# A change to a kernel

A Trainium2 kernel in raw Bass. Each change is traced through the code before it is run; then its result is given, and at the end why.

## The inputs

From the reference program:

~~~python
kernel_name = 'mk_vit_tower_postln_d1_tok_img768_r4_d5e3ba'
~~~

The reference program's inputs, by name, type and shape:

~~~text
x: float32 [64, 3, 96, 96]
L0_tok_W: float32 [192, 768]
L0_tok_b: float32 [192]
L0_attn_w_qkv: float32 [192, 576]
L0_attn_w_proj: float32 [192, 192]
L0_attn_b_proj: float32 [192]
L0_attn_temperature: float32 [12, 1, 1]
L0_ffn_input_ids: int32 [1, 512]
L0_ffn_gate_w: float32 [192, 8]
L0_ffn_gate_bias: float32 [8]
L0_ffn_w1: float32 [8, 192, 768]
L0_ffn_w2: float32 [8, 768, 192]
L0_ffn_w3: float32 [8, 192, 768]
L0_ffn_w1s: float32 [192, 768]
L0_ffn_w2s: float32 [768, 192]
L0_ffn_w3s: float32 [192, 768]
~~~

## The kernel

This version passes the check below. Parts that the changes do not touch are left out, as marked.

~~~python
from contextlib import ExitStack
import numpy as np
import concourse.bass as bass
from concourse import mybir
ALU = mybir.AluOpType
ACT = mybir.ActivationFunctionType
AX = mybir.AxisListType
F32 = mybir.dt.float32
F16 = mybir.dt.float16
I32 = mybir.dt.int32
IMAGES, CHAN, SIDE, PATCH = 64, 3, 96, 16
GRID = SIDE // PATCH
N = GRID * GRID
TOKENS = IMAGES * N
D_IN = CHAN * PATCH * PATCH
C = 192
# ... lines 17 to 22 left out
ROWS = HH * N
G = 8
GT = G * N
GROUPS = IMAGES // G
TM = 96
GTILES = GT // TM
E, I = 8, 768
IC = I // 128
XT = 128
SHT = TOKENS // XT
RTILES = (2 * TOKENS + E * (XT - 1)) // XT
ALLT = SHT + RTILES
SH1 = 12
SCALE = HD ** -0.5
EPS = 1e-5
# ... lines 38 to 40 left out
C1 = 128
C2 = C - C1
UPW = 2 * I
DNW = IC * C
STW = 2 * UPW + DNW
TAIL, MAIN, DOWN = 0, UPW, 2 * UPW
MAIN_LO, DOWN_LO = STW, STW + UPW
WF = STW + UPW + DNW
XS = 1024.0
HS = 256.0
WS = 2.0 ** 14
SILU_S, CLIP_HI, CLIP_LO, H_S, Y_S = range(5)
# ... lines 53 to 58 stand in the diff
        out[name] = (at, at + width)
        at += width
    return out, at
PAR, PAR_W = _columns([
    ("wtok", KI * C), ("wq", 2 * 2 * RT), ("wk", 2 * 2 * RT), ("wv", 2 * C), ("wproj", 2 * C),
# ... lines 64 to 70 stand in the diff
        return ctx.enter_context(nc.sbuf_tensor(name, shape, dt))
    def sem(name):
        return ctx.enter_context(nc.semaphore(name))
    with ctx:
        W16 = sb("W16", [128, (E + 1) * WF], F16)
        stage = sb("stage", [128, STW])
        par = sb("par", [128, PAR_W])
        con = sb("con", [128, CON_W])
# ... lines 79 to 84 left out
        sct = sb("sct", [128, NSC, RTILES])
        ones = sb("ones", [128, 128])
        mhalf = sb("mhalf", [128, 3 * E])
        phalf = sb("phalf", [TM, GTILES * E])
        rl = sb("rl", [TM, 12, GTILES * E])
        rtop = sb("rtop", [TM, 2, GTILES])
        rout = sb("rout", [TM, GTILES, 3, E])
        ones16 = sb("ones16", [128, XT], F16)
        before16 = sb("before16", [128, XT], F16)
# ... lines 94 to 99 stand in the diff
        frs = sb("frs", [128, SHT])
        A_SIZES = [("xin", (128, KI, GT)), ("hT", (HC, 2, G, 64)), ("qblk", (RT, 2, G, ROWS)), ("kT", (RT, 2, GT)),
                   ("h0b", (HC, 2, GT)), ("vv", (128, 4, C)), ("S0", (ROWS, 16, 64)), ("S1", (ROWS, 16, 64)),
                   ("PT0", (128, 2, TRIPLES * ROWS)), ("PT1", (128, 2, TRIPLES * ROWS)), ("oT", (RT, 2, GT)),
                   ("tmask", (ROWS, 2, 2, N)), ("h1T", (HC, GTILES, 2, TM)), ("smax", (ROWS, 2, 16)),
                   ("ssum", (ROWS, 2, 16)), ("h1g", (TM, GTILES, C)), ("stats", (TM, GTILES, 6)),
# ... lines 106 to 112 stand in the diff
            names = [f"d{i}" for i in range(len(shape))]
# ... lines 114 to 121 stand in the diff
            A[name] = view(arena[0:shape[0], at:at + n], shape[1:])
            at += n
        xin, hT, qblk, kT, h0b, vv, oT, tmask, h1T = (A[n] for n in ("xin", "hT", "qblk", "kT", "h0b", "vv", "oT",
                                                                     "tmask", "h1T"))
        S, PT = [A["S0"], A["S1"]], [A["PT0"], A["PT1"]]
        smax, ssum, h1g, stats, mv, veps, rstd, ntemp = (A[n] for n in ("smax", "ssum", "h1g", "stats", "mv", "veps",
                                                                        "rstd", "ntemp"))
        def over(name, offset, shape, dt=F32):
            n = int(np.prod(shape)) * (2 if dt == F16 else 4) // 4
            v = arena[:, a_at[name] + offset:a_at[name] + offset + n]
            return view(v.bitcast(F16) if dt == F16 else v, shape)
        xt = over("xin", 0, (2, 2 * C1))
        xT16 = over("xin", 4 * C1, (2, 2, 2, XT), F16)
        sg = over("hT", 0, (I,))
        up = over("qblk", 0, (I,))
# ... lines 137 to 147 stand in the diff
        R3 = routing(0, SHT, 3, E)
        own_at = 3 * SE
        small_at = 9 * SE
        assert small_at + 3 * RTILES + 2 * SHT + 5 * E <= PAR["btok"][0] and RTILES * E <= 3 * SE
        bank = [ctx.enter_context(nc.psum_tensor(f"bank{i}", [128, 512], F32)) for i in range(8)]
        wtotal = bank[5][:, 500:501]
        wtotal_last = bank[6][:, 256:257]
# ... lines 155 to 157 left out
        def K(name):
            a, b = CON[name]
            return con[:, a:b]
# ... lines 161 to 164 left out
        wproj = P("wproj").rearrange("p (t n) -> p t n", t=2)
        wgate = P("wgate").rearrange("p (c n) -> p c n", c=2)
        ident = K("ident")
# ... lines 168 to 173 stand in the diff
        s_h0b = sem("h0b_ready")
        s_qk = sem("qk_done")
        s_q = sem("q_ready")
# ... lines 177 to 210 left out
        s_wlo = sem("weights_lo")
# ... lines 212 to 218 left out
        s_route = sem("routing_chain")
        s_both = sem("both_choices")
        s_cnt = sem("counts_done")
# ... lines 222 to 228 stand in the diff
        s_xT = sem("x_lo")
        s_ud = sem("up_done")
        s_sg = sem("silu_ready")
# ... lines 232 to 234 left out
        s_hhi = sem("h_hi")
        s_hlo = sem("h_lo")
        s_yd = sem("y_done")
# ... lines 238 to 250 stand in the diff
            eng.wait_ge(s_par, 32)
# ... lines 252 to 257 stand in the diff
                lo += 1
            if (hi - lo) // 2 > 0:
                with eng.Fori(0, (hi - lo) // 2) as it:
                    body(it * 2 + lo, 0)
                    body(it * 2 + (lo + 1), 1)
            if (hi - lo) % 2:
                body(hi - 1, 0)
# ... lines 265 to 275 stand in the diff
            def load_group(g):
                sp.dma_start(xin, xT[:, :, bass.ds(g * GT, GT)].rearrange("c p n -> p c n")).then_inc(s_xin, 16)
            def load_main(e):
                sp.dma_start(stage[:, MAIN:STW], w_all[bass.ds(e, 1), :, MAIN:STW]
                             .rearrange("o p n -> p (o n)")).then_inc(s_win[0], 16)
            def load_tail(e):
                sp.dma_start(stage[:, TAIL:MAIN], w_all[bass.ds(e, 1), :, TAIL:MAIN]
# ... lines 283 to 289 stand in the diff
                sp.dma_start(xbuf[bass.ds(g * GT, GT), :].rearrange("(t p) n -> p t n", p=TM),
                             h1g).then_inc(s_h1o, 16)
            def store_choice(g):
                sp.wait_ge(s_rc, g + 1)
                sp.dma_start(rbuf[bass.ds(g * GT, GT), :].rearrange("(t p) n -> p t n", p=TM),
                             rout[:, :, :, :].rearrange("p t w e -> p t (w e)")).then_inc(s_rco, 16)
            sp.dma_start(par[:, :], params).then_inc(s_par, 16)
            load_group(0)
            sp.dma_start(con[:, :], consts).then_inc(s_par, 16)
            load_main(0)
# ... lines 300 to 306 stand in the diff
                    sp.wait_ge(s_tok, g * 2 + 4)
                    load_group(g + 2)
                wait_apart(sp, s_wlo, g * 2 + 1)
                load_main(g + 1)
                if tail:
                    wait_apart(sp, s_wlo, g * 2 + 2)
# ... lines 313 to 316 left out
                if store:
                    store_group(g)
            group(0, choice=False)
# ... lines 320 to 343 stand in the diff
            sp.wait_ge(s_lgr, GROUPS)
# ... lines 345 to 377 stand in the diff
                def wait():
                    if mt == 0:
                        pe.wait_ge(s_xin, g * 16 + 16)
# ... lines 381 to 401 left out
            def values(g):
                pe.wait_ge(s_q, g * 2 + 2)
                for half in range(2):
                    for pair in range(2):
                        at = half * 4 + pair * 2
# ... lines 407 to 411 left out
            def scores(g, h, between=None):
# ... lines 413 to 416 left out
                for tp in range(2):
                    for b in range(4):
                        for j in range(2):
                            im, at = h * 4 + b, (tp * 4 + b) * N
# ... lines 421 to 430 left out
            def probsT(g, h):
                wait_apart(pe, s_pn, g * 2 + h + 1)
                for pair in range(2):
                    for j in range(2):
                        for tp in range(2):
                            at = ((j * 2 + tp) * 2 + pair) * 2
# ... lines 437 to 440 left out
            def heads(g, h):
# ... lines 442 to 447 left out
                for r in range(2):
                    for tp in range(2):
                        for pair in range(2):
                            for j in range(2):
                                t = 2 * tp + j
                                at = (tp * 2 + pair) * ROWS
# ... lines 454 to 471 left out
            def router_T(g, b0=2):
                pe.wait_ge(s_h1, g * GTILES + GTILES)
                for t in range(GTILES):
                    for c in range(2):
                        at = ((t % 2) * 2 + c) * TM
# ... lines 477 to 493 left out
            def counts(i):
                pe.wait_ge(s_both, 1)
                pe.wait_ge(s_xT, i + 2)
                o = bank[7][:, 2 * XT:2 * XT + SE + E]
                pe.matmul(o[:, 0:SE], before16[:, :], both[:, :], start=True, stop=False, skip_group_check=True)
                pe.matmul(o[:, SE:], ones16[:, :], both[:, SE - E:], start=False, stop=False, skip_group_check=True)
                for d in range(1, SHT + 1):
                    n = (SHT - d) * E if d > 1 else SE - E
                    if d > 1:
                        n += E
                    m = pe.matmul(o[:, d * E:d * E + n], ones16[:, :], both[:, 0:n], start=False, stop=(d == SHT),
# ... lines 505 to 511 stand in the diff
                    pe.wait_ge(s_cntr, 1)
                for c in range(2):
                    m = pe.transpose(bank[7][:, c * XT:(c + 1) * XT], xt[:, b, c * C1:(c + 1) * C1], ident)
                m.then_inc(s_xd, 1)
# ... lines 516 to 535 left out
            def D(i, off, summing=False):
                pe.wait_ge(s_hlo, i * 2 + 2)
                if not first(i):
                    pe.wait_ge(s_y, i)
# ... lines 540 to 560 left out
            pe.wait_ge(s_zero, 1)
# ... lines 562 to 603 left out
            pe.wait_ge(s_pos, 2)
            pe.wait_ge(s_wlo, 2 * (E + 1))
# ... lines 606 to 613 left out
        def _(act):
            AC = nc.scalar
            def hT_out(g):
                if not first(g):
                    act.wait_ge(s_h0b, g)
                for mt in range(2):
                    act.wait_ge(s_tok, g * 2 + mt + 1)
                    AC.activation(hT[:, mt, :, 0:N], bank[mt][0:HC, 0:GT].rearrange("p (b n) -> p b n", b=G),
                                  ACT.Identity, bias=P("btok")[0:HC, mt:mt + 1]).then_inc(s_hT, 1)
            def k_out(g):
                for tp in range(2):
                    act.wait_ge(s_qk, g * 4 + 3 + tp)
                    AC.copy(kT[:, tp, :], bank[6 + tp][0:RT, 0:GT]).then_inc(s_k, 1)
            def v_out(g):
                for half in range(2):
                    act.wait_ge(s_vd, g * 2 + half + 1)
                    AC.copy(vv[:, half * 2:half * 2 + 2, :],
                            bank[half][:, 0:2 * C].rearrange("p (a n) -> p a n", a=2)).then_inc(s_v, 1)
            def exps(g, h):
                act.wait_ge(s_sub, g * 2 + h + 1)
                AC.activation(S[h][:, :, 0:N], S[h][:, :, 0:N], ACT.Exp).then_inc(s_ex, 1)
            def probsT_out(g, h):
                for pair in range(2):
                    act.wait_ge(s_T, g * 4 + h * 2 + pair + 1)
                    AC.copy(PT[h][:, pair, :], bank[2 + pair][:, 0:TRIPLES * ROWS]).then_inc(s_PT, 1)
# ... lines 639 to 645 left out
            def logits_out(g, b0=2):
# ... lines 647 to 650 left out
                AC.activation(rl[:, 1, :], src, ACT.Abs).then_inc(s_ra, 1)
                AC.copy(rl[:, 0, :], src).then_inc(s_lgr, 1)
                act.wait_ge(s_ra, g * 3 + 1)
                AC.activation(rl[:, 2, :], rl[:, 1, :], ACT.Exp, scale=-1.0).then_inc(s_ra, 1)
            def softplus_ln(g):
                act.wait_ge(s_ra, g * 3 + 2)
                AC.activation(rl[:, 3, :], rl[:, 2, :], ACT.Ln, bias=ones[0:TM, 0:1]).then_inc(s_ra, 1)
            def weights_hi(e, parts=(0, 1)):
                wait_apart(act, s_ws, e + 1)
                for part in parts:
                    a, b = ((MAIN, STW), (TAIL, MAIN))[part]
                    AC.activation(W16[:, bass.ds(e * WF + a, b - a)], stage[:, a:b], ACT.Copy,
                                  scale=wscale[:, 0:1]).then_inc(s_whi, 1)
# ... lines 664 to 687 left out
            def scale(i, c):
                if isinstance(i, int) and (i < SH1 or i >= SH2):
                    return shc[:, c:c + 1]
                return sct[:, c, bass.ds(i - SH1, 1)]
            def x_hi(i, b):
                act.wait_ge(s_xd, i + 1)
                AC.activation(xT16[:, b, 0, :, :], bank[7][:, 0:2 * XT].rearrange("p (c n) -> p c n", c=2),
                              ACT.Copy, scale=XS).then_inc(s_xh, 1)
            def silu(i, col):
                for n in range(2):
# ... lines 698 to 700 left out
                    AC.activation(sg[:, n * (I // 2):(n + 1) * (I // 2)], bank[n][:, 0:I // 2], ACT.Silu,
                                  scale=col).then_inc(s_sg, 1)
            def h_hi(i, col):
                for q in range(2):
                    wait_apart(act, s_hd, i * 2 + q + 1)
                    AC.activation(hhT[:, 0, q * 3:q * 3 + 3, :], bank[4 + q][:, 0:3 * XT]
                                  .rearrange("p (c n) -> p c n", c=3), ACT.Copy, scale=col).then_inc(s_hhi, 1)
# ... lines 708 to 715 stand in the diff
                    x_hi(i + 1, 1 - b)
                silu(i, scale(i, SILU_S) if cur else shc[:, SILU_S:SILU_S + 1])
            act.wait_ge(s_par, 32)
            act.wait_ge(s_zero, 1)
# ... lines 720 to 744 left out
            act.wait_ge(s_pos, 2)
# ... lines 746 to 749 left out
            def routed(i, b):
                step(i, b, True, True)
                y_out(i - 1, 1 - b)
            tiles_from(act, SH1 + 3, SH2, routed)
            step(SH2, SH2 % 2, True, False)
            y_out(SH2 - 1, (SH2 - 1) % 2)
# ... lines 756 to 761 stand in the diff
            def q_out(g):
                for tp in range(2):
                    dve.wait_ge(s_qk, g * 4 + 1 + tp)
                    src = bank[tp][0:RT, 0:GT].rearrange("p (b o n) -> p b o n", b=G, o=1).to_broadcast([RT, G, HH, N])
                    msk = K("qmask")[0:RT].rearrange("p (o h u) -> p o h u", o=1, u=1).to_broadcast([RT, G, HH, N])
                    V.tensor_tensor(qblk[:, tp].rearrange("p b (h n) -> p b h n", h=HH), src, msk,
                                    ALU.mult).then_inc(s_q, 1)
# ... lines 769 to 782 left out
            def sums(g, h):
                dve.wait_ge(s_ex, g * 2 + h + 1)
                V.tensor_reduce(ssum[:, h, :], S[h][:, :, 0:N], AX.X, ALU.add).then_inc(s_su, 1)
                dve.wait_ge(s_su, g * 2 + h + 1)
                V.reciprocal(ssum[:, h, :], ssum[:, h, :]).then_inc(s_sr, 1)
            def heads_out(g, h, between=lambda: None):
                for r in range(2):
                    dve.wait_ge(s_O, g * 4 + h * 2 + r + 1)
                for k in range(HH):
                    for r in range(2):
                        src = bank[4 + r][0:RT, 0:4 * ROWS].rearrange("p (t a x) -> p t a x", t=2, a=2)[:, :, :, k * N:(k + 1) * N]
                        at = (h * 4 + r * 2) * N
                        dst = oT[:, :, at:at + 2 * N].rearrange("p t (a n) -> p t a n", a=2)
                        msk = K("omask")[0:RT, k:k + 1]
                        if k == 0:
                            V.tensor_scalar(dst, src, msk, None, ALU.mult).then_inc(s_ext, 1)
                        else:
                            dve.wait_ge(s_ext, g * 8 + h * 4 + (k - 1) * 2 + r + 1)
                            V.scalar_tensor_tensor(out=dst, in0=src, scalar=msk, in1=dst, op0=ALU.mult,
                                                   op1=ALU.add).then_inc(s_ext if k < HH - 1 else s_oT, 1)
                        between()
            def norm(g, between):
                for t in range(GTILES):
                    dve.wait_ge(s_pj, g * GTILES + min(2 * (t // 2) + 2, GTILES))
                    V.bn_stats(stats[:, t, :], bank[6 + t // 2][0:TM, (t % 2) * C:(t % 2 + 1) * C]).then_inc(s_st, 1)
# ... lines 808 to 813 left out
                V.tensor_scalar(veps, mv[:, :, 1], EPS, None, ALU.add).then_inc(s_var, 1)
# ... lines 815 to 819 left out
                for t in range(GTILES):
                    V.tensor_scalar(h1g[:, t, :], bank[6 + t // 2][0:TM, (t % 2) * C:(t % 2 + 1) * C],
                                    mv[:, t, 0:1], rstd[:, t:t + 1], ALU.subtract, ALU.mult).then_inc(s_h1, 1)
# ... lines 823 to 888 left out
            def weights_scale(e, total):
# ... lines 890 to 895 left out
                V.tensor_scalar(wstat[:, 2:3], wstat[:, 1:2], 2.0 ** 64, None, ALU.mult).then_inc(s_wst, 1)
# ... lines 897 to 900 left out
                V.tensor_scalar(wscale[:, 0:1], wstat[:, 3:4], WS, None, ALU.mult).then_inc(s_ws, 1)
            def weights_lo_main(e):
                dve.wait_ge(s_whi, e * 2 + 1)
                V.scalar_tensor_tensor(out=W16[:, bass.ds(e * WF + STW, UPW + DNW)], in0=stage[:, MAIN:STW],
                                       scalar=wscale[:, 0:1], in1=W16[:, bass.ds(e * WF + MAIN, UPW + DNW)],
                                       op0=ALU.mult, op1=ALU.subtract).then_inc(s_wlo, 1)
            def weights_lo_tail(e):
                dve.wait_ge(s_whi, e * 2 + 2)
                tail = W16[C2:128, bass.ds(e * WF + TAIL, UPW)]
                V.scalar_tensor_tensor(out=tail, in0=stage[C2:128, TAIL:MAIN], scalar=wscale[C2:128, 0:1], in1=tail,
                                       op0=ALU.mult, op1=ALU.subtract).then_inc(s_wlo, 1)
            def scale_columns(cols, r, q, done):
# ... lines 913 to 916 left out
                V.tensor_scalar(cols(Y_S), r, 1.0 / (HS * WS), None, ALU.mult).then_inc(done, 1)
            def group(g, start=False, last=False):
                steps = iter(()) if start else choice(g - 1)
# ... lines 920 to 941 left out
            def scale(i, c):
                return sct[:, c, bass.ds(i - SH1, 1)]
            def x_lo(i, b):
                dve.wait_ge(s_xh, i + 1)
                V.scalar_tensor_tensor(out=xT16[:, b, 1, :, :], in0=bank[7][:, 0:2 * XT].rearrange("p (c n) -> p c n", c=2),
                                       scalar=XS, in1=xT16[:, b, 0, :, :], op0=ALU.mult, op1=ALU.subtract).then_inc(s_xT, 1)
# ... lines 948 to 954 left out
            def up_h(i, hi, lo):
                for n in range(2):
                    part = slice(n * (I // 2), (n + 1) * (I // 2))
                    dve.wait_ge(s_ud, i * 4 + 2 * n + 2)
                    V.tensor_scalar(up[:, part], bank[2 + n][:, 0:I // 2], hi, lo, ALU.min, ALU.max).then_inc(s_up, 1)
# ... lines 960 to 963 left out
                    V.scalar_tensor_tensor(out=hh[:, part], in0=sg[:, part], scalar=SILU_LIMIT, in1=up[:, part],
                                           op0=ALU.min, op1=ALU.mult).then_inc(s_h, 1)
            def y_add(i, t):
# ... lines 967 to 973 stand in the diff
                if more:
                    x_lo(i + 1, 1 - b)
                if aside:
                    aside()
                if cur:
                    up_h(i, scale(i, CLIP_HI), scale(i, CLIP_LO))
# ... lines 980 to 982 left out
            V.tensor_copy(before16[:, :], K("before"))
            V.tensor_scalar(ntemp, P("temp")[0:ROWS], -1.0, None, ALU.mult).then_inc(s_ntemp, 1)
            dve.wait_ge(s_ntemp, 1)
            for tp in range(2):
                for j in range(2):
                    t = 2 * tp + j
                    V.tensor_scalar(tmask[:, j, tp, :], K("eye")[0:ROWS], ntemp[:, t:t + 1], 1.0,
                                    ALU.mult, ALU.add).then_inc(s_ntemp, 1)
            dve.wait_ge(s_ntemp, 5)
            dve.wait_ge(s_zero, 1)
# ... lines 993 to 999 left out
            def link(ins, wait=True):
                n[0] += 1
                ins.then_inc(s_route, 1)
                if wait:
                    dve.wait_ge(s_route, n[0])
# ... lines 1005 to 1010 left out
            posf = [routing(small_at + 3 * E + i * SHT, SHT) for i in range(2)]
            def both_choices():
                dve.wait_ge(s_rin, 16)
                V.tensor_tensor(both[:, :].rearrange("p (k e) -> p k e", k=SHT), chosen[0], chosen[1],
                                ALU.add).then_inc(s_both, 1)
            def positions():
                dve.wait_ge(s_cnt, 1)
                rows = routing(3 * SE, SHT + 1, E)
                V.tensor_copy(rows.rearrange("p k e -> p (k e)"), bank[7][:, 2 * XT:2 * XT + SE + E]).then_inc(s_cntr, 1)
# ... lines 1020 to 1029 left out
                for c in range(2):
                    link(V.tensor_tensor(cube(2 + c), chosen[c], rows[:, 0:SHT, :], ALU.mult), wait=(c == 1))
                for c in range(2):
                    link(V.tensor_reduce(posf[c], cube(2 + c), AX.X, ALU.add), wait=(c == 1))
                for c in range(2):
                    m = V.tensor_copy(pos[:, c, :], posf[c])
                m.then_inc(s_pos, 1)
            def tile_tables():
# ... lines 1038 to 1043 left out
                over = lambda v: v.rearrange("p (o e) -> p o e", o=1).to_broadcast([XT, RTILES, E])
                per = lambda v: v.rearrange("p (t o) -> p t o", o=1).to_broadcast([XT, RTILES, E])
                link(V.tensor_tensor(own, over(ends), per(K("tileno")), ALU.is_le))
# ... lines 1047 to 1053 left out
                link(V.tensor_tensor(hot, hot, over(rscale[:, 1:E + 1]), ALU.mult))
                link(V.tensor_reduce(r, hot, AX.X, ALU.add))
                link(V.reciprocal(q, r))
                scale_columns(lambda c: sct[:, c, :], r, q, s_pos)
            def weights_of_choices():
                for c in range(2):
                    link(V.tensor_tensor(cube(4), chosen[c], score, ALU.mult))
                    link(V.tensor_reduce(wgt[:, c, :], cube(4), AX.X, ALU.add))
# ... lines 1062 to 1069 stand in the diff
            steps = choice(GROUPS - 1)
            def choose(count):
                for _ in range(count):
                    next(steps, None)
            step(1, 1, False, False, aside=lambda: choose(ROUTE_GS))
            dve.wait_ge(s_h1in[0], 16)
# ... lines 1076 to 1078 left out
            for i in range(3, STRAIGHT):
                if i == 6:
                    for q in (1, 2):
                        dve.wait_ge(s_h1in[q], 16)
# ... lines 1083 to 1088 stand in the diff
                    weights_scale(E, wtotal_last)
                y_add(i - 1, i - 1)
                if i == COUNT_AT + 2:
                    weights_lo_main(E)
                elif i == COUNT_AT + 3:
# ... lines 1094 to 1101 stand in the diff
            tiles_from(dve, STRAIGHT, SH1, shared)
            dve.wait_ge(s_pos, 2)
# ... lines 1104 to 1159 stand in the diff
            for v, x in ((hT[:, :, :, N:64], 0.0), (S[0][:, :, N:64], 0.0), (S[1][:, :, N:64], 0.0),
                         (zero, 0.0), (ones[:, :], 1.0), (ones16[:, :], 1.0), (phalf[:, :], 0.5), (mhalf[:, :], -0.5)):
                m = PO.memset(v, x)
# ... lines 1163 to 1168 stand in the diff
                if before is not None:
                    pool.wait_ge(s_pj, before)
                for mt in range(2):
                    for half in range(2):
                        m = PO.tensor_scalar(
                            h0b[:, mt, half * 4 * N:(half + 1) * 4 * N].rearrange("p (r a n) -> p r a n", r=2, a=2),
                            hT[:, mt, half * 4:half * 4 + 4, 0:N].rearrange("p (a r) n -> p r a n", a=2),
                            P("bproj")[0:HC, mt:mt + 1], None, ALU.add)
                m.then_inc(s_h0b, 1)
            def normalise(g, h):
                pool.wait_ge(s_sr, g * 2 + h + 1)
                s = S[h][:, :, 0:N]
                PO.tensor_tensor(s, s, ssum[:, h, :].rearrange("p (s o) -> p s o", o=1).to_broadcast([ROWS, 16, N]),
                                 ALU.mult).then_inc(s_pn, 1)
# ... lines 1183 to 1188 left out
            def group(g, start=False, last=False):
# ... lines 1190 to 1194 left out
                PO.tensor_tensor(rstd, veps, mhalf[0:TM, 0:GTILES], ALU.pow).then_inc(s_rstd, 1)
# ... lines 1196 to 1205 left out
            PO.dma_start(rbuf[(GROUPS - 1) * GT:TOKENS, :].rearrange("(t p) n -> p t n", p=TM),
# ... lines 1207 to 1209 left out
            pool.wait_ge(s_pj, GROUPS * GTILES)
            PO.dma_start(R3.rearrange("p k w e -> p k (w e)"),
                         rbuf.rearrange("(k p) n -> p k n", p=XT)).then_inc(s_rin, 16)
# ... lines 1213 to 1240 stand in the diff
    for name, v in fields.items():
        a, b = columns[name]
        out[:v.shape[0], a:b] = v.reshape(v.shape[0], b - a)
    return out
def _triples(w):
    w = w.reshape(*w.shape[:-1], 2, 2, HH * HD)
    out = np.zeros((*w.shape[:-3], 2, RT), np.float32)
# ... lines 1248 to 1252 left out
def kernel(x, L0_tok_W, L0_tok_b, L0_attn_w_qkv, L0_attn_w_proj, L0_attn_b_proj, L0_attn_temperature,
# ... lines 1254 to 1273 left out
    head_of_row = np.full(RT, -1)
    for j in range(2):
        head_of_row[64 * j:64 * j + 48] = np.arange(48) // HD
    own = (head_of_row[:, None] == np.arange(HH)).astype(np.float32)
    consts = _pack(CON, CON_W, 128, {
        "ident": np.eye(128, dtype=np.float32),
        "before": np.triu(np.ones((XT, XT), np.float32), 1),
# ... lines 1281 to 1286 stand in the diff
        "upto": np.broadcast_to(np.tril(np.ones((E, E), np.float32)).reshape(-1), (128, E * E)),
        "below": np.broadcast_to(np.tril(np.full((E, E), XT, np.float32), -1).reshape(-1), (128, E * E)),
    })
    w1 = np.concatenate([f(L0_ffn_w1s)[None], f(L0_ffn_w1)])
    w3 = np.concatenate([f(L0_ffn_w3s)[None], f(L0_ffn_w3)])
    w2 = np.concatenate([f(L0_ffn_w2s)[None], f(L0_ffn_w2)])
    w_up = np.concatenate([w1, w3], 2)
    tail = np.concatenate([w_up[:, C1:], w_up[:, C1:]], 1)
    down = w2.reshape(E + 1, IC, 128, C).transpose(0, 2, 1, 3).reshape(E + 1, 128, DNW)
    arrays = {
        "xT": patches.reshape(KI, 128, TOKENS), "params": params, "consts": consts,
        "w_all": np.concatenate([tail, w_up[:, :C1], down], 2)}
    arrays = {n: np.ascontiguousarray(a) for n, a in arrays.items()}
    nc = bacc.Bacc("TRN2", target_bir_lowering=False, num_devices=1)
    aps = {n: nc.dram_tensor(n, a.shape, F32, kind="ExternalInput").ap() for n, a in arrays.items()}
# ... lines 1302 to 1309 stand in the diff
    return r.results[0]["out"].reshape(IMAGES, N, C)
~~~

## The check

Each version is built for the chip and then run in the instruction-level simulator with its race detector on. The run must end, and the outputs must be finite and agree with the reference within bounds. A version can fail by a data race, a semaphore race, a deadlock, NaN or inf, wrong values, a read of memory that it has not written, or a refusal by the build. The simulator fills memory that was never written with NaN and refuses most reads of bytes that still belong to an earlier tile. The race detector takes semaphore waits and drains, with what follows from them, as order. Queue order serves between TensorE's matmuls and transposes, except in the row-tile case below; on another engine it does not order a compute instruction's write after an earlier compute instruction's read, whatever the distance. It also counts as data races, when nothing orders them, two engines on one PSUM bank and 32-partition quadrant, reads included; two matmuls from different row tiles of one tiling mode into one bank and quadrant; and two Pool instructions in which different Q7 cores both read or both write the same 16 partitions, the cores being counted from each operand's start partition. A wait on an engine's compute instruction covers its earlier compute instructions. Most reads of SBUF or PSUM bytes last written under another tensor's name are refused, padding included.

## Change 1, to the kernel above

~~~diff
--- before.py
+++ after.py
@@ -53,6 +53,8 @@
 NSC = 5
 ROUTE_G = 20
 ROUTE_GS = 9
+HW = C + 2
+ROW_ID, ROW_W = C, C + 1
 def _columns(fields):
     at, out = 0, {}
     for name, width in fields:
@@ -64,7 +66,7 @@
     ("btok", 2), ("bproj", 2), ("wgate", 2 * E), ("temp", TRIPLES), ("gbias", E)])
 CON, CON_W = _columns([
     ("ident", 128), ("before", XT), ("eye", N), ("qmask", HH), ("omask", HH), ("rank8", E),
-    ("steps", SHT), ("tileno", RTILES), ("upto", E * E), ("below", E * E)])
+    ("rowid", SHT), ("padid", 1), ("steps", SHT), ("tileno", RTILES), ("upto", E * E), ("below", E * E)])
 def build_program(nc, xT, params, consts, w_all, out, xbuf, dbuf, ybuf, rbuf):
     ctx = ExitStack()
     def sb(name, shape, dt=F32):
@@ -94,6 +96,9 @@
         both = sb("both", [128, SHT * E], F16)
         pos = sb("pos", [XT, 2, SHT], I32)
         wgt = sb("wgt", [XT, 2, SHT])
+        slot = sb("slot", [XT, RTILES, 2])
+        slot_ys = sb("slot_ys", [XT, RTILES])
+        fnm = sb("fnm", [128, SHT])
         fstats = sb("fstats", [128, SHT, 6])
         fmv = sb("fmv", [128, SHT, 2])
         fve = sb("fve", [128, SHT])
@@ -106,7 +111,7 @@
                    ("mv", (TM, GTILES, 2)), ("veps", (TM, GTILES)), ("rstd", (TM, GTILES)), ("ntemp", (ROWS, TRIPLES))]
         arena_w = sum(int(np.prod(s[1:])) for _, s in A_SIZES)
         B_FROM = sum(int(np.prod(dict(A_SIZES)[n][1:])) for n in ("xin", "hT", "qblk", "kT", "h0b"))
-        arena = sb("arena", [128, max(arena_w, B_FROM + 2 * SHT * C)])
+        arena = sb("arena", [128, max(arena_w + HW, B_FROM + SHT * (HW + C))])
         def view(v, shape):
             if len(shape) == 1:
                 return v
@@ -114,8 +119,7 @@
             return v.rearrange(f"p ({' '.join(names)}) -> p {' '.join(names)}", **dict(zip(names, shape)))
         a_at, at = {}, 0
         A = {}
-        zero = arena[:, arena_w:arena_w + C]
-        assert arena_w + C <= arena.shape[1]
+        zero = arena[:, arena_w:arena_w + HW]
         for name, shape in A_SIZES:
             n = int(np.prod(shape[1:]))
             a_at[name] = at
@@ -137,11 +141,12 @@
         hh = over("qblk", I, (I,))
         yy = over("kT", 0, (2, C))
         hhT = over("kT", 2 * C, (2, IC, XT), F16)
-        h1 = over("vv", 0, (SHT, C))
-        acc = over("vv", SHT * C, (SHT, C))
+        h1 = over("vv", 0, (SHT, HW))
+        h1_id = over("vv", 0, (SHT * HW,)).bitcast(I32).rearrange("p (k n) -> p k n", n=HW)[:, :, ROW_ID]
+        acc = over("vv", SHT * HW, (SHT, C))
         assert a_at["vv"] == B_FROM and 2 * C + IC * XT <= a_at["vv"] - a_at["kT"]
-        FS = STW // (2 * C)
-        fin = view(stage[:, 0:FS * 2 * C], (FS, 2, C))
+        assert 2 * WF == SHT * 2 * C * 2
+        fin = view(W16[:, WF:3 * WF].bitcast(F32), (SHT, 2, C))
         SE = SHT * E
         def routing(at, *shape):
             return view(par[:, at:at + int(np.prod(shape))], shape)
@@ -168,6 +173,7 @@
         s_par = sem("params_in")
         s_xin = sem("group_in")
         s_zero = sem("zeroed")
+        s_pad = sem("pad_row_made")
         s_zfill = sem("dispatch_zeroed")
         s_tok = sem("tok_done")
         s_hT = sem("hT_ready")
@@ -222,7 +228,9 @@
         s_cntr = sem("counts_read")
         s_pos = sem("positions_ready")
         s_h1in = [sem(f"h1_in{q}") for q in range(3)]
-        s_scat = sem("rows_dispatched")
+        s_wgt = sem("choice_weights")
+        s_mark = sem("second_choice_marked")
+        s_scat = [sem(f"rows_dispatched{r}") for r in range(4)]
         s_xl = [sem(f"x_in{i}") for i in range(2)]
         s_xd = sem("x_transposed")
         s_xh = sem("x_hi")
@@ -238,13 +246,19 @@
         s_y = sem("y_read")
         s_yo = [sem(f"y_out{i}") for i in range(2)]
         s_shc = sem("shared_scales")
-        s_f = [sem(f"chosen_rows_in{i}") for i in range(FS)]
+        s_wy = sem("slot_scales")
+        s_f = [sem(f"chosen_rows_in{i}") for i in range(3)]
+        s_y01 = sem("chosen_rows_added")
+        s_y01l = sem("last_chosen_rows_added")
+        s_hy = sem("last_rows_added")
         s_fa = sem("rows_added")
+        s_fnm = sem("final_mean_rstd")
         s_fst = sem("final_stats")
         s_fag = sem("final_mean_var")
         s_fv = sem("final_var")
         s_fr = sem("final_rstd")
         s_fn = sem("final_rows")
+        s_fnl = sem("last_final_rows")
         s_fo = sem("output_stored")
         def wait_apart(eng, signal, count):
             count = count if isinstance(count, int) else eng.compute_val(count)
@@ -252,6 +266,8 @@
             eng.wait_ge(signal, count)
         def first(i):
             return isinstance(i, int) and i == 0
+        def x_landed(i, b):
+            return (i - b) * 24 + 48
         def tiles_from(eng, lo, hi, body):
             if lo % 2:
                 body(lo, 1)
@@ -265,11 +281,14 @@
         SH2 = SH1 + RTILES
         ZPART = RTILES // (GROUPS - 2)
         BATCHES = [(0, 6), (6, 12), (12, 18)]
+        LATE = SHT - 2
+        NORMS = [(0, 6), (6, 12), (12, LATE), (LATE, SHT)]
+        RUNS = [(0, 0, 9), (0, 9, SHT), (1, 0, 9), (1, 9, SHT)]
+        FIN_AT = SH1 + RTILES + 5
         EMBED_AFTER = (2, 5, 8, 11, 13, 15)
         COUNT_AT = 3
         WEIGHTS_AT = COUNT_AT + 2
         STRAIGHT = SH1
-        COMBINE_LAG = 3
         block = ctx.enter_context(nc.Block())
         @block.sync
         def _(sp):
@@ -283,7 +302,7 @@
                              .rearrange("o p n -> p (o n)")).then_inc(s_win[1], 16)
             def zero_rows(tile, tiles):
                 sp.dma_start(dbuf[bass.ds(tile * XT, tiles * XT), :].rearrange("(t p) n -> p t n", p=128),
-                             zero.rearrange("p (o n) -> p o n", o=1).to_broadcast([128, tiles, C])
+                             zero.rearrange("p (o n) -> p o n", o=1).to_broadcast([128, tiles, HW])
                              ).then_inc(s_zfill, 16)
             def store_group(g):
                 sp.wait_ge(s_h1, g * GTILES + GTILES)
@@ -300,7 +319,7 @@
             load_tail(0)
             sp.wait_ge(s_tok, 2)
             load_group(1)
-            sp.wait_ge(s_zero, 1)
+            sp.wait_ge(s_pad, 1)
             zero_rows(ZPART * (GROUPS - 2), RTILES - ZPART * (GROUPS - 2))
             def group(g, load=True, choice=True, store=True, tail=True):
                 if load:
@@ -320,24 +339,29 @@
             with sp.Fori(1, GROUPS - 2) as g:
                 group(g)
             group(GROUPS - 2, load=False)
-            def load_x(buf, row, b):
-                sp.dma_start(xt[:, b, 0:C], buf[bass.ds(row, XT), :]).then_inc(s_xl[b], 16)
-                sp.dma_start(xt[:, b, C:2 * C1], buf[bass.ds(row, XT), C1:C]).then_inc(s_xl[b], 16)
+            def load_x(row, b):
+                for at, a, n in ((0, 0, C1), (C1, C1, C2), (C, C1, C2)):
+                    sp.dma_start(xt[:, b, at:at + n], xbuf[bass.ds(row, XT), a:a + n]).then_inc(s_xl[b], 16)
+            def load_slots(t, b):
+                sp.dma_start(xt[:, b, 0:C], dbuf[bass.ds(t * XT, XT), 0:C]).then_inc(s_xl[b], 16)
+                sp.dma_start(xt[:, b, C:2 * C1], dbuf[bass.ds(t * XT, XT), C1:C]).then_inc(s_xl[b], 16)
+                sp.dma_start(slot[:, bass.ds(t, 1), :], dbuf[bass.ds(t * XT, XT), C:HW]
+                             .rearrange("p (o n) -> p o n", o=1)).then_inc(s_xl[b], 16)
             sp.wait_ge(s_tok, 2 * GROUPS)
             sp.wait_ge(s_h1o, 16 * (GROUPS - 1))
-            load_x(xbuf, 0, 0)
-            load_x(xbuf, XT, 1)
+            load_x(0, 0)
+            load_x(XT, 1)
             group(GROUPS - 1, load=False, store=False, choice=False, tail=False)
             def load_h1(q):
                 lo, hi = BATCHES[q]
-                sp.dma_start(h1[:, lo:hi, :], xbuf[lo * XT:hi * XT, :].rearrange("(k p) n -> p k n", p=XT)
+                sp.dma_start(h1[:, lo:hi, 0:C], xbuf[lo * XT:hi * XT, :].rearrange("(k p) n -> p k n", p=XT)
                              ).then_inc(s_h1in[q], 16)
             sp.wait_ge(s_xd, 1)
-            load_x(xbuf, 2 * XT, 0)
+            load_x(2 * XT, 0)
             store_group(GROUPS - 1)
             store_choice(GROUPS - 2)
             sp.wait_ge(s_xd, 2)
-            load_x(xbuf, 3 * XT, 1)
+            load_x(3 * XT, 1)
             sp.wait_ge(s_wlo, 2 * GROUPS)
             load_tail(GROUPS)
             sp.wait_ge(s_h1o, 16 * GROUPS)
@@ -345,33 +369,42 @@
             sp.wait_ge(s_pj, GROUPS * GTILES)
             load_h1(0)
             sp.wait_ge(s_xd, 3)
-            load_x(xbuf, 4 * XT, 0)
+            load_x(4 * XT, 0)
             load_h1(1)
             sp.wait_ge(s_xd, 4)
-            load_x(xbuf, 5 * XT, 1)
+            load_x(5 * XT, 1)
             load_h1(2)
-            def next_x(buf, skipped, store):
+            def next_x(skipped):
                 def body(n, b):
                     sp.wait_ge(s_xd, n - 1)
-                    load_x(buf, (n - skipped) * XT, b)
-                    if store:
-                        store_y(n - 4, b)
+                    load_x((n - skipped) * XT, b)
                 return body
-            def store_y(i, b):
-                sp.wait_ge(s_y, i + 1)
-                sp.dma_start(ybuf[bass.ds((i - SH1) * XT, XT), :], yy[:, b, :]).then_inc(s_yo[b], 16)
-            routed, again = (dbuf, SH1), (xbuf, RTILES)
-            tiles_from(sp, 6, SH1, next_x(xbuf, 0, False))
-            sp.wait_ge(s_scat, 16 * 2 * SHT)
-            tiles_from(sp, SH1, SH1 + 4, next_x(*routed, False))
-            tiles_from(sp, SH1 + 4, SH2, next_x(*routed, True))
-            tiles_from(sp, SH2, SH2 + 4, next_x(*again, True))
-            tiles_from(sp, SH2 + 4, ALLT, next_x(*again, False))
-            for q, (lo, hi) in enumerate(BATCHES):
-                sp.wait_ge(s_fn, q + 1)
+            def next_slots(n, b):
+                sp.wait_ge(s_xd, n - 1)
+                load_slots(n - SH1, b)
+            def load_chosen(q):
+                lo, hi = BATCHES[q]
+                sp.dma_start(fin[:, lo:hi, :, :].rearrange("p k c n -> p k (c n)"),
+                             ybuf[2 * lo * XT:2 * hi * XT, :].rearrange("(k p c) n -> p k (c n)", p=XT, c=2)
+                             ).then_inc(s_f[q], 16)
+            tiles_from(sp, 6, SH1, next_x(0))
+            for (c, lo, hi), done in zip(RUNS, s_scat):
+                sp.wait_ge(done, 16 * (hi - lo))
+            tiles_from(sp, SH1, SH2, next_slots)
+            tiles_from(sp, SH2, FIN_AT, next_x(RTILES))
+            for b in range(2):
+                sp.wait_ge(s_yo[b], 16 * ((RTILES + 1 - b) // 2))
+            for q in (2, 0, 1):
+                load_chosen(q)
+            tiles_from(sp, FIN_AT, ALLT, next_x(RTILES))
+            for q, (lo, hi) in enumerate(NORMS):
+                if hi < SHT:
+                    sp.wait_ge(s_fn, q + 1)
+                else:
+                    sp.wait_ge(s_fnl, 1)
                 sp.dma_start(out[lo * XT:hi * XT, :].rearrange("(k p) n -> p k n", p=XT),
                              acc[:, lo:hi, :]).then_inc(s_fo, 16)
-            sp.wait_ge(s_fo, 16 * len(BATCHES))
+            sp.wait_ge(s_fo, 16 * len(NORMS))
         @block.tensor
         def _(pe):
             def embed(g, mt):
@@ -505,7 +538,7 @@
                                   skip_group_check=True)
                 m.then_inc(s_cnt, 1)
             def X(i, b):
-                pe.wait_ge(s_xl[b], (i - b) * 16 + 32)
+                pe.wait_ge(s_xl[b], x_landed(i, b))
                 if not first(i):
                     pe.wait_ge(s_xT, i)
                 if isinstance(i, int) and i == COUNT_AT + 2:
@@ -708,8 +741,17 @@
             def y_out(i, b, reused=True):
                 if reused:
                     act.wait_ge(s_yo[b], (i - (SH1 + b)) * 8)
+                act.wait_ge(s_wy, i - (SH1 - 1))
                 wait_apart(act, s_yd, i + 1)
-                AC.activation(yy[:, b, :], bank[6][:, 0:C], ACT.Copy, scale=scale(i, Y_S)).then_inc(s_y, 1)
+                AC.activation(yy[:, b, :], bank[6][:, 0:C], ACT.Copy,
+                              scale=slot_ys[:, bass.ds(i - SH1, 1)]).then_inc(s_y, 1)
+            def final_norm(q):
+                lo, hi = NORMS[q]
+                act.wait_ge(s_fnm, q + 1)
+                for k in range(lo, hi):
+                    m = AC.activation(acc[:, k, :], acc[:, k, :], ACT.Identity, scale=frs[:, k:k + 1],
+                                      bias=fnm[:, k:k + 1])
+                m.then_inc(s_fn, 1)
             def step(i, b, prev, cur, more=True):
                 h_hi(i - 1, scale(i - 1, H_S) if prev else shc[:, H_S:H_S + 1])
                 if more:
@@ -756,6 +798,8 @@
             tiles_from(act, SH2 + 1, ALLT - 1, lambda i, b: step(i, b, False, False))
             step(ALLT - 1, (ALLT - 1) % 2, False, False, more=False)
             h_hi(ALLT - 1, shc[:, H_S:H_S + 1])
+            for q in range(len(NORMS) - 1):
+                final_norm(q)
         @block.vector
         def _(dve):
             V = nc.vector
@@ -967,7 +1011,7 @@
                 dve.wait_ge(s_yd, i + 1)
                 V.scalar_tensor_tensor(out=acc[:, bass.ds(t, 1), :].rearrange("p o n -> p (o n)"), in0=bank[6][:, 0:C],
                                        scalar=shc[:, Y_S:Y_S + 1],
-                                       in1=h1[:, bass.ds(t, 1), :].rearrange("p o n -> p (o n)"),
+                                       in1=h1[:, bass.ds(t, 1), 0:C].rearrange("p o n -> p (o n)"),
                                        op0=ALU.mult, op1=ALU.add).then_inc(s_y, 1)
             def step(i, b, prev, cur, more=True, aside=None):
                 h_lo(i - 1, scale(i - 1, H_S) if prev else shc[:, H_S:H_S + 1])
@@ -1062,8 +1106,11 @@
                 link(V.tensor_tensor(posf[0], wgt[:, 0, :], wgt[:, 1, :], ALU.add))
                 link(V.tensor_scalar(posf[0], posf[0], 1e-6, None, ALU.max))
                 link(V.reciprocal(posf[0], posf[0]))
-                for c in range(2):
-                    link(V.tensor_tensor(wgt[:, c, :], wgt[:, c, :], posf[0], ALU.mult))
+                for q in range(3):
+                    dve.wait_ge(s_h1in[q], 16)
+                V.tensor_copy(h1_id, K("rowid"))
+                V.tensor_tensor(h1[:, :, ROW_W], wgt[:, 0, :], posf[0], ALU.mult)
+                V.tensor_tensor(wgt[:, 1, :], wgt[:, 1, :], posf[0], ALU.mult).then_inc(s_wgt, 1)
             CLIPS = shc[:, CLIP_HI:CLIP_HI + 1], shc[:, CLIP_LO:CLIP_LO + 1]
             up_h(0, *CLIPS)
             x_lo(1, 1)
@@ -1083,6 +1130,7 @@
                 step(i, i % 2, False, False)
                 if i == COUNT_AT:
                     both_choices()
+                    weights_of_choices()
                     positions()
                 if i == COUNT_AT + 1:
                     dve.wait_ge(s_yd, i)
@@ -1094,8 +1142,6 @@
                     weights_lo_tail(E)
                 elif i == COUNT_AT + 4:
                     tile_tables()
-                elif i == COUNT_AT + 5:
-                    weights_of_choices()
             def shared(i, b):
                 step(i, b, False, False)
                 y_add(i - 1, i - 1)
@@ -1104,56 +1150,51 @@
             step(SH1, 0, False, True)
             y_add(SH1 - 1, SH1 - 1)
             tiles_from(dve, SH1 + 1, SH2, lambda i, b: step(i, b, True, True))
-            def combine(pair):
-                ks = (2 * pair, 2 * pair + 1)
-                rows = [acc[:, k, :] for k in ks]
-                for k in ks:
-                    dve.wait_ge(s_f[k % FS], 32 * (k // FS + 1))
-                dve.wait_ge(s_y, ks[1] + 1 if ks[1] < SH1 else ks[1] + 1 + RTILES)
-                for c in range(2):
-                    for k, row in zip(ks, rows):
-                        if c == 1:
-                            dve.wait_ge(s_fa, 2 * ks[0] + k % 2 + 1)
-                        V.scalar_tensor_tensor(out=row, in0=fin[:, k % FS, c, :], scalar=wgt[:, c, k:k + 1], in1=row,
-                                               op0=ALU.mult, op1=ALU.add).then_inc(s_fa, 1)
-                for k, row in zip(ks, rows):
-                    dve.wait_ge(s_fa, 2 * ks[0] + k % 2 + 3)
-                    V.bn_stats(fstats[:, k, :], row).then_inc(s_fst, 1)
-                for k in ks:
+            def finish(q):
+                lo, hi = NORMS[q]
+                rows = acc[:, lo:hi, :]
+                if hi < SHT:
+                    dve.wait_ge(s_y01, q + 1)
+                    V.tensor_tensor(rows, rows, fin[:, lo:hi, 0, :], ALU.add).then_inc(s_fa, 1)
+                    dve.wait_ge(s_fa, q + 1)
+                else:
+                    dve.wait_ge(s_y, ALLT)
+                for k in range(lo, hi):
+                    V.bn_stats(fstats[:, k, :], acc[:, k, :]).then_inc(s_fst, 1)
+                for k in range(lo, hi):
                     dve.wait_ge(s_fst, k + 1)
                     V.bn_aggr(fmv[:, k, :], fstats[:, k, :]).then_inc(s_fag, 1)
-                for q, (lo, hi) in enumerate(BATCHES):
-                    if ks[1] == hi - 1:
-                        dve.wait_ge(s_fag, hi)
-                        V.tensor_scalar(fve[:, lo:hi], fmv[:, lo:hi, 1], EPS, None, ALU.add).then_inc(s_fv, 1)
-            def final_norm(q):
+                dve.wait_ge(s_fag, hi)
+                V.tensor_scalar(fve[:, lo:hi], fmv[:, lo:hi, 1], EPS, None, ALU.add).then_inc(s_fv, 1)
+            def mean_rstd(q):
+                lo, hi = NORMS[q]
                 dve.wait_ge(s_fr, q + 1)
-                for k in range(*BATCHES[q]):
+                V.scalar_tensor_tensor(out=fnm[:, lo:hi], in0=fmv[:, lo:hi, 0], scalar=-1.0, in1=frs[:, lo:hi],
+                                       op0=ALU.mult, op1=ALU.mult).then_inc(s_fnm, 1)
+            def last_norm():
+                lo, hi = NORMS[-1]
+                dve.wait_ge(s_fr, len(NORMS))
+                for k in range(lo, hi):
                     m = V.tensor_scalar(acc[:, k, :], acc[:, k, :], fmv[:, k, 0:1], frs[:, k:k + 1],
                                         ALU.subtract, ALU.mult)
-                m.then_inc(s_fn, 1)
-            pair, normed = 0, 0
-            def combine_next():
-                nonlocal pair, normed
-                combine(pair)
-                pair += 1
-                if 2 * pair == BATCHES[normed][1] + 2:
-                    final_norm(normed)
-                    normed += 1
+                m.then_inc(s_fnl, 1)
             for i in range(SH2, ALLT):
                 step(i, i % 2, i == SH2, False, more=(i < ALLT - 1))
                 if i > SH2:
+                    if i - 1 - RTILES == LATE:
+                        dve.wait_ge(s_hy, 1)
                     y_add(i - 1, i - 1 - RTILES)
-                if i - SH2 >= COMBINE_LAG:
-                    combine_next()
+                if i == ALLT - 1:
+                    finish(0)
             h_lo(ALLT - 1, shc[:, H_S:H_S + 1])
-            while 2 * pair < SHT - 2:
-                combine_next()
+            finish(1)
+            mean_rstd(0)
             y_add(ALLT - 1, SHT - 1)
-            combine_next()
-            while normed < len(BATCHES):
-                final_norm(normed)
-                normed += 1
+            finish(2)
+            mean_rstd(1)
+            finish(3)
+            mean_rstd(2)
+            last_norm()
         @block.gpsimd
         def _(pool):
             PO = nc.gpsimd
@@ -1163,6 +1204,7 @@
             m.then_inc(s_zero, 1)
             pool.wait_ge(s_zero, 1)
             pool.wait_ge(s_par, 32)
+            PO.tensor_copy(zero.bitcast(I32)[:, ROW_ID:ROW_ID + 1], K("padid")).then_inc(s_pad, 1)
             def h0b_out(g):
                 before = None if first(g) else pool.compute_val(g * GTILES)
                 wait_apart(pool, s_hT, g * 2 + 2)
@@ -1213,28 +1255,54 @@
             for q in range(3):
                 pool.wait_ge(s_h1in[q], 16)
             pool.wait_ge(s_zfill, 16 * (GROUPS - 1))
+            pool.wait_ge(s_wgt, 1)
             pool.wait_ge(s_pos, 1)
-            for k in range(SHT):
-                for c in range(2):
+            def dispatch(r):
+                c, lo, hi = RUNS[r]
+                for k in range(lo, hi):
                     PO.indirect_dma_start(dbuf[:, :], bass.IndirectOffsetOnAxis(ap=pos[:, c, k:k + 1], axis=0),
-                                          h1[:, k, :], None).then_inc(s_scat, 16)
+                                          h1[:, k, :], None).then_inc(s_scat[r], 16)
+            def second_choice(r):
+                c, lo, hi = RUNS[r]
+                pool.wait_ge(s_scat[r], 16 * (hi - lo))
+                PO.tensor_scalar(h1_id[:, lo:hi], K("rowid")[:, lo:hi], 1.0, None, ALU.add).then_inc(s_mark, 1)
+                PO.tensor_copy(h1[:, lo:hi, ROW_W], wgt[:, 1, lo:hi]).then_inc(s_mark, 1)
+                pool.wait_ge(s_mark, 2 * r + 2)
+            dispatch(0)
+            dispatch(1)
+            second_choice(0)
+            dispatch(2)
+            second_choice(1)
+            dispatch(3)
+            def store_slots(t):
+                pool.wait_ge(s_y, SH1 + t + 1)
+                PO.indirect_dma_start(ybuf[:, :], bass.IndirectOffsetOnAxis(ap=slot[:, t, 0:1].bitcast(I32), axis=0),
+                                      yy[:, t % 2, :], None).then_inc(s_yo[t % 2], 16)
+            pool.wait_ge(s_pos, 2)
+            for t in range(RTILES):
+                pool.wait_ge(s_xl[t % 2], x_landed(SH1 + t, t % 2))
+                PO.tensor_tensor(slot_ys[:, t:t + 1], slot[:, t, 1:2], sct[:, Y_S, t:t + 1],
+                                 ALU.mult).then_inc(s_wy, 1)
+                if t > 0:
+                    store_slots(t - 1)
+            store_slots(RTILES - 1)
+            def add_chosen(lo, hi, signal):
+                PO.tensor_tensor(fin[:, lo:hi, 0, :], fin[:, lo:hi, 0, :], fin[:, lo:hi, 1, :],
+                                 ALU.add).then_inc(signal, 1)
             def final_rstd(q):
-                lo, hi = BATCHES[q]
+                lo, hi = NORMS[q]
                 pool.wait_ge(s_fv, q + 1)
                 PO.tensor_tensor(frs[:, lo:hi], fve[:, lo:hi], mhalf[:, 0:hi - lo], ALU.pow).then_inc(s_fr, 1)
-            pool.wait_ge(s_wlo, 2 * (E + 1))
-            for b in range(2):
-                pool.wait_ge(s_yo[b], 16 * ((RTILES + 1 - b) // 2))
-            for k in range(SHT):
-                if k >= FS:
-                    pool.wait_ge(s_fa, 4 * ((k - FS) // 2) + 4)
-                for c in range(2):
-                    PO.indirect_dma_start(fin[:, k % FS, c, :], None, ybuf[:, :],
-                                          bass.IndirectOffsetOnAxis(ap=pos[:, c, k:k + 1], axis=0)
-                                          ).then_inc(s_f[k % FS], 16)
-                if k == SHT - 3:
-                    final_rstd(0)
-            for q in range(1, len(BATCHES)):
+            pool.wait_ge(s_f[2], 16)
+            add_chosen(LATE, SHT, s_y01l)
+            pool.wait_ge(s_y01l, 1)
+            PO.tensor_tensor(h1[:, LATE:SHT, 0:C], h1[:, LATE:SHT, 0:C], fin[:, LATE:SHT, 0, :],
+                             ALU.add).then_inc(s_hy, 1)
+            for q in range(3):
+                if q < 2:
+                    pool.wait_ge(s_f[q], 16)
+                add_chosen(*NORMS[q], s_y01)
+            for q in range(len(NORMS)):
                 final_rstd(q)
 def _pack(columns, width, rows, fields):
     out = np.zeros((rows, width), np.float32)
@@ -1281,6 +1349,8 @@
         "eye": np.tile(np.eye(N, dtype=np.float32), (HH, 1)),
         "qmask": own * np.float32(SCALE),
         "omask": own,
+        "rowid": 2.0 * (np.arange(SHT, dtype=np.float32)[None, :] * XT + np.arange(XT, dtype=np.float32)[:, None]),
+        "padid": 2.0 * TOKENS + np.arange(XT, dtype=np.float32)[:, None],
         "rank8": np.broadcast_to(np.arange(E, 0, -1, dtype=np.float32), (128, E)),
         "steps": np.broadcast_to(np.arange(SHT, dtype=np.float32) * XT, (128, SHT)),
         "tileno": np.broadcast_to(np.arange(RTILES, dtype=np.float32), (128, RTILES)),
@@ -1302,8 +1372,8 @@
     out = nc.dram_tensor("out", (TOKENS, C), F32, kind="ExternalOutput").ap()
     rows = RTILES * XT
     xbuf = nc.dram_tensor("xbuf", (TOKENS, C), F32, kind="Internal").ap()
-    dbuf = nc.dram_tensor("dbuf", (rows, C), F32, kind="Internal").ap()
-    ybuf = nc.dram_tensor("ybuf", (rows, C), F32, kind="Internal").ap()
+    dbuf = nc.dram_tensor("dbuf", (rows, HW), F32, kind="Internal").ap()
+    ybuf = nc.dram_tensor("ybuf", (2 * TOKENS + XT, C), F32, kind="Internal").ap()
     rbuf = nc.dram_tensor("rbuf", (TOKENS, 3 * E), F32, kind="Internal").ap()
     build_program(nc, **aps, out=out, xbuf=xbuf, dbuf=dbuf, ybuf=ybuf, rbuf=rbuf)
     r = run_bass_kernel_spmd(nc, [arrays], core_ids=[0])
~~~

### Trace

1. Hunks in order.
   - Constants HW=194, ROW_ID=192, ROW_W=193; columns `rowid` and `padid` in `con`.
   - New buffers `slot`, `slot_ys`, `fnm`. The arena is resized; `zero`, `h1`, `acc` and `h1_id` are laid out anew.
   - `fin` moves from `stage` to `W16[:, WF:3 * WF]`.
   - New semaphores s_pad, s_wgt, s_mark, s_scat[4], s_wy, s_f[3], s_y01, s_y01l, s_hy, s_fnm, s_fnl.
   - SP: three DMAs per x tile, `load_slots`, `load_chosen`, outputs in four parts.
   - PE: the `x_landed` wait. ACT: `y_out` with `slot_ys`, and `final_norm`.
   - DVE: `weights_of_choices` moves to step 3; `finish`, `mean_rstd` and `last_norm` replace `combine`.
   - Pool: pad row, dispatch in runs, scatter into `ybuf`, chosen-row sums.
   - Host: `dbuf` is 194 wide, `ybuf` has 4736 rows.

2. Sizes. TOKENS=2304, SHT=18, RTILES=5624//128=43, SH2=55, ALLT=61, FIN_AT=60, LATE=16. UPW=1536, DNW=1152, STW=4224, WF=6912; 2*WF=13824=18*2*192*2, so the new assertion holds. `h1` takes 3492 words and `acc` 3456, inside B_FROM+6948. SBUF growth is about 0.8 KiB (arena 36 words, `con` 19, `slot` 86, `slot_ys` 43, `fnm` 18). Some allocations (lines 79 to 84) and the widths behind `par` are left out, so the total cannot be formed.

3. Does `x_landed` match the loads? For b=0, i=0 gives 48 and i=2 gives 96; for b=1, i=1 gives 48. `load_x` and `load_slots` each issue three DMAs of 16. Tile n is loaded after `sp.wait_ge(s_xd, n - 1)`, when tile n-2 has been transposed, so PE has already seen the full count of the previous fill. No increment of a later fill can satisfy an earlier wait. Parities hold at the joins: 12..54 ends with body(54,0), 55 is done alone with b=1, then come 56..59, then body(60,0).

4. Who writes the slot columns? Real rows get the id from `V.tensor_copy(h1_id, K("rowid"))` and the weight from the product into `h1[:, :, ROW_W]`. Padding gets `PO.tensor_copy(zero.bitcast(I32)...)` after s_zero, and SP waits on s_pad before the first zero-fill. Pool waits s_zfill 112 before dispatch. `zero` lies over acc rows 15 and 16, whose first y_add comes after the routed phase, hence after the zero-fill. NaN cannot enter from there.

5. Is the moved `weights_of_choices` ordered? `both_choices` has waited s_rin. Its scratch instructions are linked with waits. The last reads of posf[0] have no wait after them, and `positions` later overwrites posf. Before that write stand the `link(...cube..., wait=(c == 1))` waits on later DVE instructions, which cover the reads. Could waiting on all s_h1in at i=3 stall? step(3) has consumed tile 4's x_hi, so s_xd is at least 5; SP needs only 4 to issue load_h1(2). It moves on.

6. Dispatch: RUNS have 9 DMAs each. `second_choice(0)` waits s_scat[0]>=144, rewrites rows 0..8, and waits s_mark>=2; run 1 waits for 4. Runs 0 and 1 have finished reading their rows before those change. SP waits all four semaphores at 144 before load_slots, so the routed loads see all rows.

7. Routed output, by hand. t=0: Pool waits s_xl[0]>=x_landed(12,0)=336 (seven fills of 48), writes slot_ys, s_wy=1. ACT i=12 waits s_wy>=1. t=1: s_wy=2, then `store_slots(0)` waits s_y>=13: twelve y_add plus one y_out. Buffer reuse: i=14 waits s_yo[0]>=16, which is the scatter of t=0. Final counts are 22*16 and 21*16, as SP awaits. ACT never needs a store that Pool issues behind a wait on that same tile, so there is no cycle.

8. Do the scatters collide in `ybuf`? Real ids are 2*token+choice, each unique. Padding rows all go to 4608+p, so two adjacent tiles with padding on the same p name the same DRAM rows. Up to 43 tiles are provided for 36 full tiles plus rounding, so trailing tiles 41 and 42 could both be pure padding, depending on the routing. store_slots(42) follows s_y>=55, and ACT had waited only for t=40's store through s_yo[0]; t=41's DMA is on s_yo[1]. The Trainium skill, on DMA bandwidth and descriptors, says that DMAs on one queue are unordered without a completion wait. So this overlap is not closed. Both writes carry zeros (zero row, weight zero), and nobody reads rows 4608 and up. Whether indirect DRAM destinations are resolved by address in the check is not shown; it remains a possible data race.

9. `fin` over experts 1 and 2: SP's s_yo waits follow the scatters, which follow ACT reading every routed PE result. Index 0 is the shared expert, the only one used after SH2. The bytes stay under the name W16. `load_chosen` reads rows 2*lo*128 to 2*hi*128, at most 4608, all written by real choices.

10. Tail. s_hy needs s_f[2], which SP issues before loading tile 60; DVE waits s_hy at i=60 before y_add(59,16). SP's s_yo waits need only routed tiles up to 54, while x tiles through 59 are already loaded. The Pool write to `h1[:, LATE:SHT, 0:C]` comes after runs 2 and 3 have finished reading, by s_scat to SP, load_slots, s_xl, Pool. The values add up: rows 16 and 17 get both choices through h1, the others through fin.

11. Norms. finish(0..2) wait s_y01 1..3; finish(3) waits s_y>=61=18+43. s_fst and s_fag run to 18. Pool's four final_rstd follow s_fv 1..4. DVE issues each finish(q) before mean_rstd(q), so no cycle arises. ACT computes x*rstd + (-mean*rstd) after s_fnm; last_norm signals s_fnl. In-place writes of `acc` follow the bn_stats through s_fag, s_fv, s_fr. SP stores after s_fn 1..3 and s_fnl, then waits 64.

12. Operands: Pool touches only SBUF; the f32 to int32 conversions involve integers up to 4735, exact in fp32. Each VectorE instruction has at most one PSUM input.

13. Weighing: counts, lifetimes and values close. The riskiest new access is the unordered padding scatter of step 8, harmless in value and detectable only if indirect destinations are tracked by address. The new `fin` reuse, the largest overlay, is closed by `sp.wait_ge(s_yo[b], 16 * ((RTILES + 1 - b) // 2))`. The forecast is a pass, with a data race as the main alternative.

Verdict before the run: it passes the check (chance of passing: 70 in 100).

### Result

The version failed with a data race.

~~~text
RaceCondition: Single-core race (core 0)
WRITE(ybuf) without proper synchronization with prior op WRITE(ybuf) that updates y_out1 to 160, but this WRITE only waited on y_out1 >= 144. Both are SDMA packets (numbered per (queue, engine) ring, over the whole run, in the order their producers registered them): prior is packet #57 on SWDGE queue 0 (qPoolDynamic) engine 3; current is packet #58 on SWDGE queue 0 (qPoolDynamic) engine 3: same ring (engine 3), but no packet from #57 up to (not including) #58 carries DMB or WB, and a bit on the later packet itself orders nothing before it. Remedy: DMB or WB on the earlier packet (or one betwee [cut]
Prior Instruction I-5258 :  PL DMACopy out=[dt.float32@ybuf_set:[[192, 4736], [1, 192]]] in=[dt.float32@arena_set+4672:[[12580, 128], [1, 192]], dt.int32@slot_set+38:[[86, 128], [1, 1]], R[Pool_last_index_5256]] queue=qPoolDynamic mode=Copy oob_is_err=True cce_op=AluOpType.bypass single_packet=False ant_dge_precooked=False  update:S[y_out1]+=16
Current Instruction I-5264 :  PL DMACopy out=[dt.float32@ybuf_set:[[192, 4736], [1, 192]]] in=[dt.float32@arena_set+4480:[[12580, 128], [1, 192]], dt.int32@slot_set+40:[[86, 128], [1, 1]], R[Pool_last_index_5262]] queue=qPoolDynamic mode=Copy oob_is_err=True cce_op=AluOpType.bypass single_packet=False ant_dge_precooked=False  update:S[y_out0]+=16
~~~

## Trying a fix

Step 8 found it: `slot_set+38` and `slot_set+40` are tiles 19 and 20, whose scatters meet in `ybuf`. The prior one ends `y_out1` at 160; the current one had only 144. A repair must order each scatter after its predecessor; one wait in `store_slots` covers every pair.

~~~diff
--- before.py
+++ after.py
@@ -1277,4 +1277,6 @@
             def store_slots(t):
                 pool.wait_ge(s_y, SH1 + t + 1)
+                if t > 0:
+                    pool.wait_ge(s_yo[(t - 1) % 2], 16 * ((t + 1) // 2))
                 PO.indirect_dma_start(ybuf[:, :], bass.IndirectOffsetOnAxis(ap=slot[:, t, 0:1].bitcast(I32), axis=0),
                                       yy[:, t % 2, :], None).then_inc(s_yo[t % 2], 16)
~~~

Tile 20 now waits for `s_yo[1]` at 160, the full count of tile 19, and tile 42 waits for 336. Chained waits order all 43 scatters. An awaited scatter has already been issued and needs nothing further from Pool, so no cycle arises. Later increments of the same semaphore are issued after the wait. The main risk is a second fault in the tail, where `fin`, `h1` and `acc` change hands, which this race may have hidden. Chance of passing: 85 in 100.

The patched version passed the check.

The pass confirms that awaiting the preceding scatter removes the race; the patched version was not run on a chip. The patch cures the fault. It gives up the overlap of neighbouring scatters, also of pairs that share no row. "A repair must order each scatter after its predecessor" is too strong: separate padding rows for even and odd tiles would also do, since scatters two apart are already ordered.

## Why change 1 failed

The deciding rule is on the DMA page of the Trainium skill: running on one queue, even of one DMA engine, does not order a DMA's write after an earlier DMA's write; the order that the page offers is a wait on the earlier one's completion semaphore. Before the change, `store_y` wrote each tile to its own 128 rows of `ybuf`, so its stores needed no order among themselves.

On the chip the shared rows are 4608 and up, and `load_chosen` reads at most row 4607, so either landing order leaves the output unchanged (not run).

The trace in hindsight. Step 8 found the hazard: DMAs on one queue are "unordered without a completion wait", and padding names the same rows. Step 13 then discounted it as "detectable only if indirect destinations are tracked by address" and forecast a pass, although the check counts overlapping writes that nothing orders as data races, in DRAM too as the message shows, and names no exception for harmless values. The "only if" was also false: a test by whole tensor would have objected as well.

Step 8 rightly named any two adjacent tiles with padding on the same `p`. Tiles 41 and 42 were only its example; the `y_out` wait lags two tiles everywhere, so the reported pair 19 and 20 is the same case.

One case of overlap follows from the sizes, though how likely it is depends on the routing: 43 tiles are provided for 4608 choices, 36 full tiles plus rounding over eight experts, so two wholly padded trailing tiles arise whenever at most 41 are used.

Other counts recount correctly: 336 for the first routed wait, 16*22 and 16*21 for the stores, 6948 words for `h1` and `acc`. The patched version passed with all of them unchanged. Step 8's remark that nobody reads those rows is right, but it bears on the chip and not on this check.

To carry over. When scatters send padding to shared dummy rows, check that each scatter is ordered, directly or through a chain of waits, after the completion of every earlier one that can name the same row; a wait for buffer reuse two tiles back does not order neighbours, and unread rows still count in this check.
